# A change to a kernel

A Trainium2 kernel in raw Bass. Each change is traced through the code before it is run; then its result is given, and at the end why.

## The inputs

From the reference program:

~~~python
kernel_name = 'mk_decoder_preln_d4_seqx_r8_1fc3be'
~~~

The reference program's inputs, by name, type and shape:

~~~text
x: float32 [4, 256, 256]
ctx_1024: float32 [4, 256, 128]
fside_BxS2xS2_0: float32 [4, 256, 256]
fside_BxSx2_0: float32 [4, 256, 2]
L0_attn_norm_w: float32 [256]
L0_attn_in_proj_w: float32 [6448, 256]
L0_attn_conv_w: float32 [3072, 4]
L0_attn_conv_b: float32 [3072]
L0_attn_dt_bias: float32 [48]
L0_attn_A_log: float32 [48]
L0_attn_D_param: float32 [48]
L0_attn_inner_norm_w: float32 [3072]
L0_attn_out_proj_w: float32 [256, 3072]
L0_attn_conv_state: float32 [1, 3072, 3]
L0_attn_ssm_state: float32 [1, 48, 128, 64]
L0_xattn_Wq: float32 [128, 128]
L0_xattn_bq: float32 [128]
L0_xattn_Wk: float32 [128, 128]
L0_xattn_bk: float32 [128]
L0_ffn_gate_w: float32 [256, 64]
L0_ffn_gate_proj: float32 [64, 256, 96]
L0_ffn_up_proj: float32 [64, 256, 96]
L0_ffn_down_proj: float32 [64, 96, 256]
L1_attn_Wq: float32 [256, 256]
L1_attn_bq: float32 [256]
L1_attn_Wk: float32 [256, 256]
L1_attn_bk: float32 [256]
L1_attn_Wv: float32 [256, 256]
L1_attn_bv: float32 [256]
L1_attn_Wo: float32 [256, 256]
L1_attn_bo: float32 [256]
L1_xattn_in_proj_w: float32 [256, 128]
L1_xattn_conv_w: float32 [256, 4]
L1_xattn_conv_b: float32 [256]
L1_xattn_x_proj_w: float32 [40, 256]
L1_xattn_dt_proj_w: float32 [256, 8]
L1_xattn_dt_proj_b: float32 [256]
L1_xattn_A_log: float32 [256, 16]
L1_xattn_D: float32 [256]
L1_ffn_weight: float32 [256, 256]
L1_ffn_bias: float32 [256]
L2_attn_Wq: float32 [256, 256]
L2_attn_Wk: float32 [64, 256]
L2_attn_Wv: float32 [64, 256]
L2_attn_Wo: float32 [256, 256]
L2_ffn_w_r: float32 [256]
L2_ffn_b_r: float32 []
L2_ffn_w1: float32 [256, 1024]
L2_ffn_b1: float32 [1024]
L2_ffn_w2: float32 [1024, 256]
L2_ffn_b2: float32 [256]
L3_attn_W_in: float32 [8224, 256]
L3_attn_W_out: float32 [256, 2048]
L3_attn_gamma: float32 [2048]
L3_attn_beta: float32 [2048]
L3_attn_D: float32 [32, 64]
L3_xattn_Wq: float32 [256, 256]
L3_xattn_Wkv: float32 [128, 512]
L3_xattn_Wout: float32 [256, 256]
L3_xattn_bout: float32 [256]
L3_ffn_wg: float32 [256, 8]
L3_ffn_w1: float32 [8, 128, 256]
L3_ffn_w2: float32 [8, 256, 128]
~~~

## The kernel

This version passes the check below. Parts that the changes do not touch are left out, as marked.

~~~python
from contextlib import ExitStack
import numpy as np
import concourse.bass as bass
from concourse import mybir
F32 = mybir.dt.float32
BF16 = mybir.dt.bfloat16
ALU = mybir.AluOpType
ACT = mybir.ActivationFunctionType
AX = mybir.AxisListType.X
P = 128
B = 4
S = 256
D = 256
KT = D // P
ST = S // P
NT = B * ST
CTX = 128
# ... lines 18 to 24 left out
class Stage:
    def __init__(self, nc, name):
        self.nc, self.name, self.stack, self.sems = nc, name, ExitStack(), []
# ... lines 28 to 34 left out
    def sbuf(self, name, shape, dtype=F32):
        return self.stack.enter_context(self.nc.sbuf_tensor(f"{self.name}_{name}", shape, dtype))
    def psum(self, name, shape, dtype=F32):
        return self.stack.enter_context(self.nc.psum_tensor(f"{self.name}_{name}", shape, dtype))
# ... lines 39 to 49 left out
    def link(instruction):
        count[0] += 1
        instruction.then_inc(sem, 1)
        engine.wait_ge(sem, count[0])
        return instruction
# ... lines 55 to 60 left out
def normalize(nc, g, loads=(), rms=False, early=None):
# ... lines 62 to 70 left out
        v_chain, var_ready, a_chain, rstd_ready, xn_ready, transposed, copied, added = st.sem(
            "v_chain", "var_ready", "a_chain", "rstd_ready", "xn_ready", "transposed", "copied", "added")
# ... lines 73 to 156 left out
def mamba2(nc, g):
    res, xT, ident, identb, maskT = g["res"], g["xT"], g["ident"], g["identb"], g["maskT"]
    I = g["in"]
    with Stage(nc, "l0w") as wst:
        w_in = wst.sbuf("w_in", [P, KT, 2 * L0_I + 2 * L0_N + L0_H])
        w_out = wst.sbuf("w_out", [P, L0_J, D])
        h0 = wst.sbuf("h0", [P, L0_I])
        chan = wst.sbuf("chan", [P, L0_J, 10])
        heads = wst.sbuf("heads", [L0_H, 2])
# ... lines 166 to 172 left out
            exp_done = st.sem("exp_done")
# ... lines 174 to 506 left out
def row3(rows, h, groups, n=3):
    at = 32 * (h % groups)
    return rows[at:at + n, h // groups, :]
def log_decays(nc, outs, rowsL, rowsR, heads, groups, identb, maskT, last_rows=()):
# ... lines 511 to 518 left out
        last = nc.tensor.matmul(out.rearrange("p (n c) -> p n c", c=P)[:, 0:3:2, :], identb[:, :],
                                maskT[:, None, :].broadcast_to([P, 2, P]), start=False, stop=True)
    return last
def context_mix(nc, g):
    res, xT, I = g["res"], g["xT"], g["in"]
    with Stage(nc, "l0xw") as wst:
        w = wst.sbuf("w", [CTX, 2, CTX])
        bias = wst.sbuf("bias", [CTX, 2])
        normalize(nc, g, [(w[:, :, :], I["l0x_w"]), (bias[:, :], I["l0x_b"]), (g["ctxT"][:, :, :], I["ctxT"])])
        with Stage(nc, "l0x") as st:
# ... lines 529 to 539 left out
            with st.block() as block:
# ... lines 541 to 576 left out
                def _(act):
                    for b in range(B + 1):
# ... lines 579 to 591 left out
                        if b < B:
# ... lines 593 to 595 left out
                            for n in range(KT):
                                nc.scalar.activation(att[:, b % 2, n, :], pE[:, b % 2, n, :], ACT.Exp,
                                                     bias=small[:, b % 2, 0, n:n + 1],
                                                     accum_out=small[:, b % 2, 1, n:n + 1]).then_inc(att_done, 1)
                @block.vector
                def _(dve):
                    link = in_order(dve, v_chain)
                    for b in range(B + 1):
# ... lines 604 to 612 left out
                        if b >= 1:
                            dve.wait_ge(mixed, b)
                            now = res4(res)[:, b - 1, :, :]
# ... lines 616 to 618 left out
def mixture(nc, g):
    res, xT, I = g["res"], g["xT"], g["in"]
    TOK = B * S
    with Stage(nc, "moe") as wst:
# ... lines 623 to 626 left out
        with Stage(nc, "moer") as st:
# ... lines 628 to 633 left out
            loaded, logits, v_chain, shifted, exp_done = st.sem("loaded", "logits", "v_chain", "shifted", "exp_done")
# ... lines 635 to 680 left out
        with nc.Fori(0, MOE_E // MOE_UNROLL) as turn, Stage(nc, "moee") as st:
            R, U = MOE_RING, MOE_UNROLL
            LAG = 3
# ... lines 684 to 704 left out
            (cast, wt_ready, g_done, u_done, g_read, u_read, exp_done, one_plus, ln_done, inv_done, gated, h_done,
             o_done, o_act, o_dve, used) = st.sem(
                "cast", "wt_ready", "g_done", "u_done", "g_read", "u_read", "exp_done", "one_plus", "ln_done",
                "inv_done", "gated", "h_done", "o_done", "o_act", "o_dve", "used")
            with st.block() as block:
# ... lines 710 to 764 left out
                def _(act):
                    nc.scalar.preload_act_table_set(EXP_LN)
                    for e in range(U + LAG):
                        if e < U:
# ... lines 769 to 774 left out
                            nc.scalar.activation(ex[:, e % 4, :], gb[:, e % 4, :], ACT.Exp,
                                                 scale=-1.0).then_inc(exp_done, 1)
                        if e >= LAG:
                            i = e - LAG
                            act.wait_ge(o_done, i + 1)
                            if i >= 2:
                                act.wait_ge(used, i - 1)
# ... lines 782 to 784 left out
                        if 1 <= e <= U:
# ... lines 786 to 791 left out
                            nc.scalar.activation(ex[:, i % 4, :], lx[:, i % 2, :], ACT.Exp,
                                                 scale=-1.0).then_inc(inv_done, 1)
                @block.vector
                def _(dve):
                    dve.wait_ge(wt_ready, 1)
                    for e in range(U + LAG):
                        if e < U:
# ... lines 799 to 803 left out
                            dve.wait_ge(exp_done, e + 1)
                            nc.vector.tensor_scalar(ex[:, e % 4, :], ex[:, e % 4, :], 1.0, MOE_BIG, ALU.add,
                                                    ALU.min).then_inc(one_plus, 1)
                        if e >= LAG:
# ... lines 808 to 812 left out
                            for t in range(NT):
# ... lines 814 to 817 left out
                                if i >= 1 and t == 0:
                                    dve.wait_ge(used, i)
# ... lines 820 to 822 left out
                            last.then_inc(used, 1)
# ... lines 824 to 837 left out
TOK = B * S
HALF = TOK // 2
PAIRS = ((0, 0), (0, 1), (1, 0), (1, 1), (0, 2), (2, 0))
def split3(nc, link, c, r, parts):
    link(nc.vector.tensor_copy(parts[0], c))
    link(nc.vector.tensor_tensor(r, c, parts[0], ALU.subtract))
# ... lines 844 to 851 stand in the diff
        qf = st.sbuf("qf", [P, 2, HALF])
        t1 = st.sbuf("t1", [P, HALF])
        rest = st.sbuf("rest", [P, HALF])
        parts = st.sbuf("parts", [P, 2, 3, HALF], BF16)
# ... lines 856 to 858 left out
        proj, taken, qf_done, split_done, v_chain, v_proj, v_done = st.sem(
            "proj", "taken", "qf_done", "split_done", "v_chain", "v_proj", "v_done")
        sent = st.sem("sent0", "sent1")
        def srcs(src, k, cols):
            return src[:, k, cols] if src.shape[1] > 1 else src[:, 0, cols]
# ... lines 864 to 870 stand in the diff
                    for weight, ps in ((w, pm), (ws, pw)):
                        if weight is None:
                            continue
                        kts = weight.shape[1]
# ... lines 875 to 878 left out
                for t in range(NT):
                    if t >= 2:
                        pe.wait_ge(v_done, t - 1)
                    kts = vw.shape[1]
                    for k in range(kts):
                        last = nc.tensor.matmul(pv[:, t % 2, 0:heads * hd], srcs(vsrc, k, slice(t * P, (t + 1) * P)),
                                                vw[:, k, :], start=(k == 0), stop=(k == kts - 1))
# ... lines 886 to 893 stand in the diff
                            act.wait_ge(split_done, u - 1)
                        nc.scalar.activation(qf[0:width, u % 2, :], pm[0:width, u % 2, :], ACT.Identity,
                                             bias=0.0 if bias is None else bias).then_inc(taken, 1)
                if vb is None:
                    for t in range(NT):
                        act.wait_ge(v_proj, t + 1)
                        nc.scalar.copy(vaug[:, t, :, 0:hd], pv[:, t % 2, 0:heads * hd].rearrange(
                            "p (h d) -> p h d", d=hd)).then_inc(v_done, 1)
# ... lines 902 to 911 stand in the diff
                        dve.wait_ge(proj, u + 1)
                        def table(a):
                            if a.shape[1] == S:
                                return a[0:width, None, :].broadcast_to([width, HALF // S, S])
                            return a[0:width, half * HALF:(half + 1) * HALF].rearrange("p (b s) -> p b s", s=S)
                        def by_s(a):
                            return a.rearrange("p (b s) -> p b s", s=S)
                        link(nc.vector.tensor_tensor(by_s(t1[0:width, :]), by_s(pm[0:width, u % 2, :]),
                                                     table(tables[0]), ALU.mult))
                        nc.vector.tensor_tensor(by_s(now), by_s(pw[0:width, u % 2, :]),
                                                table(tables[1]), ALU.mult).then_inc(taken, 1)
                        dve.wait_ge(taken, u + 1)
                        link(nc.vector.tensor_tensor(now, now, t1[0:width, :], ALU.add))
# ... lines 925 to 931 stand in the diff
                    for t in range(NT):
                        dve.wait_ge(v_proj, t + 1)
                        nc.vector.tensor_tensor(
                            vaug[:, t, :, 0:hd], pv[:, t % 2, 0:heads * hd].rearrange("p (h d) -> p h d", d=hd),
# ... lines 936 to 962 stand in the diff
        mrest = st.sbuf("mrest", [H, S])
        mparts = st.sbuf("mparts", [H, 2, 3, S], BF16)
        ex = st.sbuf("ex", [P, XR, ST, S])
        quad = st.sbuf("quad", [P, 2, S])
# ... lines 967 to 969 left out
        pA = st.psum("pA", [P, 2, 2, S])
        pS = st.psum("pS", [P, 2, ST, S])
        pV = st.psum("pV", [P, 2, 512])
        pX = st.psum("pX", [P, 512])
        pE = st.psum("pE", [P, 512])
# ... lines 975 to 983 stand in the diff
            return P if causal and t == 0 else S
        def quad_at(j, lag):
            q = (j - lag) // 4
            return q if (j - lag) % 4 == 0 and 0 <= q < B * NQ else None
        def batch_at(j, lag):
            u = (j - lag) // H
            return u if (j - lag) % H == 0 and 0 <= u < B else None
        with st.block() as block:
            @block.sync
            def _(sp):
                def load_stacks(u, *stacks, part=slice(0, 1), of=1):
# ... lines 995 to 1016 stand in the diff
                for u in range(B):
                    if u >= 2:
                        pool.wait_ge(used, (u - 1) * NQ)
                    nc.gpsimd.tensor_copy(vb[:, u % 2, :, :, 0:HD + 1], vaug[:, u * ST:(u + 1) * ST, :, :]
                                          ).then_inc(v_in, 1)
            @block.tensor
            def _(pe):
                def first_scores(at):
                    u, n = at // H, at % H
                    t, pair = n // (H // 2), n % (H // 2)
                    if n == 0:
                        pe.wait_ge(q_in[u], 16 * (6 if u < RING else 12))
                        pe.wait_ge(k_in[u], 16 * (7 if u < RING else 12))
                    if at >= 2:
# ... lines 1031 to 1038 stand in the diff
                    last.then_inc(scored, 1)
                def shifted_scores(at):
                    u, h = at // H, at % H
                    if h == 0:
                        pe.wait_ge(m_rows[u], 16 * 3)
                    if at >= 2:
                        pe.wait_ge(exp_done, at - 1)
# ... lines 1046 to 1052 left out
                    last.then_inc(scored2, 1)
                def outputs(at):
                    u, q = at // NQ, at % NQ
                    if q == 0:
                        pe.wait_ge(v_in, u + 1)
                    pe.wait_ge(exp_done, 4 * (at + 1))
                    if at >= 2:
                        pe.wait_ge(quad_copied, at - 1)
# ... lines 1061 to 1066 left out
                    last.then_inc(used, 1)
                def turn_quad(at):
                    pe.wait_ge(quad_copied, at + 1)
# ... lines 1070 to 1074 left out
                    last.then_inc(quad_turned, 1)
                def turn_max(u):
                    pe.wait_ge(maxed, (u + 1) * H)
                    if u >= 2:
                        pe.wait_ge(added, u - 1)
                    for t in range(ST):
                        last = nc.tensor.transpose(pE[0:H, t * P:(t + 1) * P], negm[:, u % 2, t, :], ident[:, :])
# ... lines 1082 to 1088 stand in the diff
                                                       o[:, u % 2, t, k * P:(k + 1) * P], ident[:, :])
                    last.then_inc(turned, 1)
                def project(u):
                    pe.wait_ge(oT_done, u + 1)
                    for t in range(ST):
# ... lines 1094 to 1097 left out
                for i in STEPS:
# ... lines 1099 to 1108 left out
                        turn_max(batch_at(i, H + MAX_AT))
                    if batch_at(j, O_AT) is not None:
                        turn_o(batch_at(j, O_AT))
                    if batch_at(j, PROJ_AT) is not None:
                        project(batch_at(j, PROJ_AT))
# ... lines 1114 to 1121 stand in the diff
                        act.wait_ge(scored2, at + 1)
                        if at >= XR and at % 4 == 0:
                            act.wait_ge(used, (at - XR) // 4 + 1)
                        if causal:
                            nc.scalar.activation(ex[:, at % XR, 0, :], pS[:, at % 2, 0, :], ACT.Exp, scale=scale)
                            nc.scalar.activation(ex[:, at % XR, 1, P:S], pS[:, at % 2, 1, P:S], ACT.Exp,
                                                 scale=scale).then_inc(exp_done, 1)
                        else:
                            nc.scalar.activation(ex[:, at % XR, :, :], pS[:, at % 2, :, :], ACT.Exp,
                                                 scale=scale).then_inc(exp_done, 1)
                    q = quad_at(at, OUT_AT + 1)
                    if q is not None:
                        act.wait_ge(used, q + 1)
# ... lines 1135 to 1140 stand in the diff
                        if u >= 1:
                            act.wait_ge(outp, u)
                        nc.scalar.copy(oT[:, :, :], pE[:, :].rearrange("p (k q) -> p k q", k=KT)).then_inc(oT_done, 1)
            @block.vector
            def _(dve):
                link = in_order(dve, v_chain)
                def maximum(at):
                    u, n = at // H, at % H
                    t, pair = n // (H // 2), n % (H // 2)
                    dve.wait_ge(scored, at + 1)
                    nc.vector.tensor_reduce(negm[:, u % 2, t, 2 * pair:2 * pair + 2], pA[:, at % 2, :, 0:keys(t)],
                                            AX, ALU.max, negate=True).then_inc(maxed, 1)
                def normalized(at):
                    u, q = at // NQ, at % NQ
                    dve.wait_ge(quad_turned, at + 1)
                    heads = pX[:, 0:ST * P].rearrange("p (t h d) -> p t h d", t=ST, h=4)
                    link(nc.vector.reciprocal(rden[:, at % 2, :, :], heads[:, :, :, HD]))
                    for t in range(ST):
                        last = nc.vector.tensor_tensor(
# ... lines 1160 to 1172 stand in the diff
                        now = res4(res)[:, u, t, :]
                        proj = pE[:, t * D:(t + 1) * D]
                        if b_out is None:
                            last = nc.vector.tensor_tensor(now, now, proj, ALU.add)
                        else:
                            link(nc.vector.tensor_tensor(o[:, u % 2, t, :], b_out[:, :], proj, ALU.add))
                            last = nc.vector.tensor_tensor(now, now, o[:, u % 2, t, :], ALU.add)
                    last.then_inc(added, 1)
                for i in STEPS:
                    j = i - LAG
                    if i < N:
# ... lines 1184 to 1191 stand in the diff
    I, xT = g["in"], g["xT"]
    H, HD = 16, 16
    src = xT[:, :, :, :].rearrange("p k b s -> p k (b s)")
    with Stage(nc, "l1") as st:
        w = st.sbuf("w", [P, KT, 4, D])
        bias = st.sbuf("bias", [P, 2, KT])
# ... lines 1198 to 1208 stand in the diff
    KD = NKV * HD
# ... lines 1210 to 1227 stand in the diff
    src = xT[:, :, :, :].rearrange("p k b s -> p k (b s)")
    csrc = g["ctxT"][:, :, :].rearrange("p (k b) s -> p k (b s)", k=1)
    with Stage(nc, "l3x") as st:
        w = st.sbuf("w", [P, KT, 3, D])
        wk = st.sbuf("wk", [P, 1, 3, D])
# ... lines 1233 to 1249 stand in the diff
PI_C = float(np.float32(TWO_PI - PI_A - PI_B))
ROUND = 12582912.0
def axial_tables(nc, g, rope):
    I = g["in"]
    with Stage(nc, "axial") as st:
        pos = st.sbuf("pos", [P, TOK])
        meta = st.sbuf("meta", [P, 2])
        ang = st.sbuf("ang", [P, TOK])
        turns = st.sbuf("turns", [P, TOK])
        loaded, v_chain, ready, sine = st.sem("loaded", "v_chain", "ready", "sine")
        with st.block() as block:
            @block.sync
            def _(sp):
                sp.dma_start(pos[:, :], I["l3x_pos"]).then_inc(loaded, 16)
                sp.dma_start(meta[:, :], I["l3x_meta"]).then_inc(loaded, 16)
# ... lines 1265 to 1286 left out
            def _(act):
                for n in range(2):
                    act.wait_ge(ready, n + 1)
                    nc.scalar.activation(rope[:, n, :], rope[:, n, :], ACT.Sin).then_inc(sine, 1)
# ... lines 1291 to 1293 left out
def mamba1(nc, g):
    res, xn, I = g["res"], g["xn"], g["in"]
    with Stage(nc, "m1w") as wst:
# ... lines 1297 to 1303 left out
        with Stage(nc, "m1p") as st:
            exp_done = st.sem("exp_done")
            with st.block() as block:
                @block.scalar
                def _(act):
                    nc.scalar.activation(a[:, :, :], a[:, :, :], ACT.Exp).then_inc(exp_done, 1)
                @block.vector
                def _(dve):
                    dve.wait_ge(exp_done, 1)
# ... lines 1313 to 1317 left out
        with Stage(nc, "m1a") as st:
# ... lines 1319 to 1324 left out
            (proj, zeroed, raw_done, conv_done, v_chain, gate_sig, sig_done, u_done, xd_proj, xd_done, dt_proj, a_chain,
             soft_done, sent) = st.sem("proj", "zeroed", "raw_done", "conv_done", "v_chain", "gate_sig", "sig_done",
                                       "u_done", "xd_proj", "xd_done", "dt_proj", "a_chain", "soft_done", "sent")
            with st.block() as block:
# ... lines 1329 to 1353 left out
                def _(act):
# ... lines 1355 to 1367 left out
                    for n in range(M1_ET):
                        act.wait_ge(dt_proj, n + 1)
                        nc.scalar.activation(soft[:, 0, n, :], px[:, n, :, :].rearrange("p a s -> p (a s)"),
                                             ACT.Identity, bias=chan[:, n, 5:6]).then_inc(a_chain, 1)
# ... lines 1372 to 1374 left out
                        nc.scalar.activation(soft[:, 2, n, :], soft[:, 1, n, :], ACT.Exp,
                                             scale=-1.0).then_inc(a_chain, 1)
                        act.wait_ge(a_chain, 3 * n + 3)
                        nc.scalar.activation(soft[:, 3, n, :], soft[:, 2, n, :], ACT.Ln,
                                             bias=1.0).then_inc(soft_done, 1)
# ... lines 1380 to 1413 left out
        with Stage(nc, "m1b") as st:
            CH, NCH, R = M1_CH, M1_N // M1_CH, 3
# ... lines 1416 to 1427 left out
            units = [(b, n, c) for b in range(B) for n in range(M1_ET) for c in range(NCH)]
            READ_AT, TURN_AT, ADD_AT = 1, 2, 4
            with st.block() as block:
# ... lines 1431 to 1459 left out
                def _(dve):
# ... lines 1461 to 1471 left out
                    def add(b):
                        dve.wait_ge(turned, b + 1)
                        now = res4(res)[:, b, :, :]
# ... lines 1475 to 1514 left out
    res, xT, I = g["res"], g["xT"], g["in"]
    with Stage(nc, "l1fw") as wst:
        w = wst.sbuf("w", [P, KT, D])
        bias = wst.sbuf("bias", [P, D])
# ... lines 1519 to 1571 left out
    res, xT, I = g["res"], g["xT"], g["in"]
# ... lines 1573 to 1579 left out
        before = wst.sbuf("before", [P, ST, S])
# ... lines 1581 to 1672 left out
    res, xT, I = g["res"], g["xT"], g["in"]
# ... lines 1674 to 1782 left out
        rows = st.sbuf("rows", [P, 3, G4])
# ... lines 1784 to 1791 left out
        tiles = pt[:, :].rearrange("p (n c) -> p n c", n=G4)
        po = pt[:, 0:G * ST * O].rearrange("p (n c) -> p n c", c=O)
        (v_chain, ratio, a_chain, guess, scaled, turned, q_done, q_turned, qT_done, wbc_done, wrow_ps, wrow_done,
         outp, stepped) = st.sem("v_chain", "ratio", "a_chain", "guess", "scaled", "turned", "q_done", "q_turned",
# ... lines 1796 to 1890 left out
    res, xT, I = g["res"], g["xT"], g["in"]
# ... lines 1892 to 1935 left out
def mamba3(nc, g, before=None):
    I = g["in"]
    with Stage(nc, "l3w") as wst:
        w_in = wst.sbuf("w_in", [P, KT, 4 * L3_I + L3_H])
        w_out = wst.sbuf("w_out", [P, L3_J, D + 1])
# ... lines 1941 to 1945 left out
        rows = [(rowsL[:, :, :], I["ones_rows"][0:38]), (rowsR[:, :, :], I["ones_rows"][0:38])]
        if before is None:
            normalize(nc, g, weights + rows)
        else:
            early = nc.alloc_semaphore("l3_early", num=SEM_EARLY)
# ... lines 1951 to 1964 left out
def mamba3_heads(nc, g, name, m):
# ... lines 1966 to 1970 left out
    with Stage(nc, name) as st:
# ... lines 1972 to 1983 left out
        py = st.psum("py", [P, 512])
# ... lines 1985 to 1989 left out
        with st.block() as block:
# ... lines 1991 to 2042 left out
            def _(act):
                for j in range(L3_J):
# ... lines 2045 to 2056 left out
                    nc.scalar.activation(sig[:, j % 2, :], pz[:, 0:S], ACT.Tanh,
                                         scale=0.5).then_inc(sig_done, 1)
# ... lines 2059 to 2061 left out
                    nc.scalar.activation(xd[:, j % 2, :], ptr[:, 0:S], ACT.Copy,
                                         scale=chan[:, j, 0:1]).then_inc(xd_done, 1)
# ... lines 2064 to 2070 left out
            def _(dve):
                for j in range(L3_J + 2):
                    if j < L3_J:
# ... lines 2074 to 2079 left out
                        dve.wait_ge(exp_done, j + 1)
# ... lines 2081 to 2105 left out
def mamba3_ends(nc, g, name, m, end, start):
    res, xT = g["res"], g["xT"]
    w_in, w_out, gw, rowsL, rowsR = m["w_in"], m["w_out"], m["gw"], m["rowsL"], m["rowsR"]
    xin, xtok, yz, squares = m["xin"], m["xtok"], m["yz"], m["squares"]
    XC, ZC, BC, CC, AC = L3_COLS
    NQ = L3_I // 512
    with Stage(nc, name) as st:
# ... lines 2113 to 2127 left out
        with st.block() as block:
# ... lines 2129 to 2133 left out
            def _(pe):
# ... lines 2135 to 2140 left out
                if end is not None:
                    for t in range(ST):
# ... lines 2143 to 2146 left out
                        nc.tensor.matmul(pq[:, t, 0:1], squares[:, cols], g["ones"][:, 0:1],
                                         start=True, stop=True).then_inc(used, 1)
# ... lines 2149 to 2164 left out
            def _(act):
# ... lines 2166 to 2168 left out
                if end is not None:
# ... lines 2170 to 2172 left out
                    nc.scalar.activation(small[:, 5, :], small[:, 4, :], ACT.Exp, scale=-0.5).then_inc(guess, 1)
# ... lines 2174 to 2179 left out
            def _(dve):
# ... lines 2181 to 2187 left out
                if end is not None:
                    dve.wait_ge(used, ST)
# ... lines 2190 to 2192 left out
                    nc.vector.tensor_tensor(small[:, 3, :], small[:, 1, :], small[:, 2, :],
                                            ALU.subtract).then_inc(var_ready, 1)
# ... lines 2195 to 2222 left out
            def _(sp):
                if start is not None:
                    sp.wait_ge(split_done, 1)
                    for q in range(L3_G):
                        for n in range(3):
                            at = 32 * q + n
                            of = slice(q, L3_H, L3_G)
                            sp.dma_start(rowsR[at:at + 1, :, :], cs[of, n, :]).then_inc(rows, 16)
                            sp.dma_start(rowsL[at + 3:at + 4, :, :], cs[of, 3 + n, :]).then_inc(rows, 16)
                    sp.wait_ge(rows, 16 * 6 * L3_G)
STAGES = {0: mamba2, 1: context_mix, 2: mixture, 3: causal_attention, 4: mamba1, 5: ternary, 6: rotary_attention,
          7: quant_experts, 8: half_tokens, 9: mamba3, 10: positional_cross, 11: top_experts}
def lay_out(inputs):
    bf16 = mybir.dt.np(BF16)
    v = {k: np.asarray(a) for k, a in inputs.items()}
    def tiles(a):
# ... lines 2239 to 2245 stand in the diff
        "identb": np.eye(P, dtype=np.float32).astype(bf16),
        "maskT": np.where(i[:, None] > i[None, :], NEG, 0.0).astype(bf16),
        "mask": np.where(i[:, None] < i[None, :], NEG, 0.0).astype(bf16),
        "ones_rows": np.ones((70, HQ, S), bf16),
# ... lines 2250 to 2257 left out
        "ctxT": np.ascontiguousarray(v["ctx_1024"].transpose(2, 0, 1)),
        "l0x_w": np.stack([v["L0_xattn_Wq"].T, v["L0_xattn_Wk"].T], axis=1),
        "l0x_b": np.stack([v["L0_xattn_bq"], v["L0_xattn_bk"]], axis=1),
        "moe_gate": tiles(v["L0_ffn_gate_w"]),
        "moe_up": np.ascontiguousarray(np.concatenate([v["L0_ffn_gate_proj"], v["L0_ffn_up_proj"]], axis=2)
# ... lines 2263 to 2289 stand in the diff
    o["m1_chan"] = tiles(np.concatenate([v["L1_xattn_conv_w"], v["L1_xattn_conv_b"][:, None],
                                         v["L1_xattn_dt_proj_b"][:, None], v["L1_xattn_D"][:, None]], axis=1))
    o["m1_a_log"] = tiles(v["L1_xattn_A_log"])
    o["l1f_w"] = tiles(v["L1_ffn_weight"])
# ... lines 2294 to 2320 left out
def build(nc, I, out, stages=range(12)):
    ctx = ExitStack()
    g = {"in": I}
    def sbuf(name, shape, dtype=F32):
        return ctx.enter_context(nc.sbuf_tensor(name, shape, dtype))
    with ctx:
        g["bc_rows"] = nc.dram_tensor("bc_rows", (2 * M1_N, B * S), F32, kind="Internal").ap()
        g["score_row"] = nc.dram_tensor("score_row", (1, B * S), F32, kind="Internal").ap()
        g["parts"] = [nc.dram_tensor(f"parts_{n}", (3, D, B * S), BF16, kind="Internal").ap() for n in "qk"]
# ... lines 2330 to 2368 left out
def kernel(**inputs):
# ... lines 2370 to 2373 left out
    I = {name: nc.dram_tensor(f"in_{name}", a.shape, mybir.dt.from_np(a.dtype), kind="ExternalInput").ap()
# ... lines 2375 to 2379 left out
~~~

## The check

Each version is built for the chip and then run in the instruction-level simulator with its race detector on. The run must end, and the outputs must be finite and agree with the reference within bounds. A version can fail by a data race, a semaphore race, a deadlock, NaN or inf, wrong values, a read of memory that it has not written, or a refusal by the build. The simulator fills memory that was never written with NaN and refuses most reads of bytes that still belong to an earlier tile.

## Change 1, to the kernel above

~~~diff
--- before.py
+++ after.py
@@ -844,8 +844,14 @@
     link(nc.vector.tensor_copy(parts[1], r))
     link(nc.vector.tensor_tensor(r, r, parts[1], ALU.subtract))
     return nc.vector.tensor_copy(parts[2], r)
-def project_heads(nc, g, name, items, v, tables=None):
+def head_parts(parts, H, HD):
+    rows = min(P, H * HD)
+    tiles = H * HD // rows
+    flat = parts.rearrange("n w t -> n (w t)")[:, 0:H * HD * TOK]
+    return flat.rearrange("n (b f w t) -> n b f w t", b=B, f=tiles, w=rows)
+def project_heads(nc, g, name, items, v, stacks):
     units = [(item, half) for item in items for half in range(2)]
+    rotary = items[0][3] is not None
     vw, vb, vsrc, vaug = v
     heads, hd = vaug.shape[2], vaug.shape[3] - 1
     with Stage(nc, name) as st:
@@ -864,7 +870,7 @@
         with st.block() as block:
             @block.tensor
             def _(pe):
-                for u, ((w, ws, bias, src, out), half) in enumerate(units):
+                for u, ((w, ws, bias, tables, src, out), half) in enumerate(units):
                     cols = slice(half * HALF, (half + 1) * HALF)
                     if u >= 2:
                         pe.wait_ge(taken, u - 1)
@@ -886,8 +892,8 @@
                     last.then_inc(v_proj, 1)
             @block.scalar
             def _(act):
-                if tables is None:
-                    for u, ((w, ws, bias, src, out), half) in enumerate(units):
+                if not rotary:
+                    for u, ((w, ws, bias, tables, src, out), half) in enumerate(units):
                         width = w.shape[2]
                         act.wait_ge(proj, u + 1)
                         if u >= 2:
@@ -902,10 +908,12 @@
             @block.gpsimd
             def _(pool):
                 nc.gpsimd.memset(vaug[:, :, :, hd:hd + 1], 1.0)
+                for stack in stacks:
+                    nc.gpsimd.memset(stack[:, :, :, :].bitcast(F32), 0.0)
             @block.vector
             def _(dve):
                 link = in_order(dve, v_chain)
-                for u, ((w, ws, bias, src, out), half) in enumerate(units):
+                for u, ((w, ws, bias, tables, src, out), half) in enumerate(units):
                     width = w.shape[2]
                     now = qf[0:width, u % 2, :]
                     if tables is not None:
@@ -925,7 +933,7 @@
                     else:
                         dve.wait_ge(taken, u + 1)
                     if u >= 2:
-                        dve.wait_ge(sent[u % 2], 16 * (u // 2))
+                        dve.wait_ge(sent[u % 2], 32 * (u // 2))
                     split3(nc, link, now, rest[0:width, :],
                            [parts[0:width, u % 2, n, :] for n in range(3)]).then_inc(split_done, 1)
                 if vb is not None:
@@ -936,27 +944,31 @@
                             vb.rearrange("p (h d) -> p h d", d=hd), ALU.add).then_inc(v_done, 1)
             @block.sync
             def _(sp):
-                for u, ((w, ws, bias, src, out), half) in enumerate(units):
+                for u, ((w, ws, bias, tables, src, out), half) in enumerate(units):
                     width = w.shape[2]
                     sp.wait_ge(split_done, u + 1)
-                    sp.dma_start(out[:, :, half * HALF:(half + 1) * HALF].rearrange("n w t -> w n t"),
-                                 parts[0:width, u % 2, :, :]).then_inc(sent[u % 2], 16)
-                sp.wait_ge(sent[0], 16 * ((len(units) + 1) // 2))
-                sp.wait_ge(sent[1], 16 * (len(units) // 2))
-def attend(nc, g, name, H, HD, NKV, causal, scale, qparts, kparts, vaug, w_out, b_out):
+                    for e in range(2):
+                        sp.dma_start(out[:, 2 * half + e, :, :].rearrange("n w t -> w n t"),
+                                     parts[0:width, u % 2, :, e * S:(e + 1) * S]).then_inc(sent[u % 2], 16)
+                sp.wait_ge(sent[0], 32 * ((len(units) + 1) // 2))
+                sp.wait_ge(sent[1], 32 * (len(units) // 2))
+def head_stacks(st, H, NKV):
+    ring = B if H + NKV <= 40 else 3
+    return st.sbuf("qs", [P, ring, H, S], BF16), st.sbuf("ks", [P, ring, NKV, S], BF16)
+def attend(nc, g, name, H, HD, NKV, causal, scale, qparts, kparts, stacks, vaug, w_out, b_out):
     res, ident, identb = g["res"], g["ident"], g["identb"]
     R6 = 6 * HD
-    RING = B if H + NKV <= 40 else 3
+    qs, ks = stacks
+    RING = qs.shape[1]
+    KR = 96
     REP = H // NKV
     NQ = H // 4
     XR = 8
     N = B * H
-    LAG = H + 8
+    LAG = H + (10 if H > 16 else 8)
     OUT_AT, TURN_AT, NORM_AT = 5, 8, 9
-    MAX_AT, O_AT, PROJ_AT, ADD_AT = 1, H + 6, H + 7, H + 8
+    MAX_AT, ROWS_AT, O_AT, PROJ_AT, ADD_AT = 1, 7, H + 6, H + 7, H + 8
     with Stage(nc, name) as st:
-        qs = st.sbuf("qs", [R6 + 3, RING, H, S], BF16)
-        ks = st.sbuf("ks", [R6 + 3, RING, NKV, S], BF16)
         vb = st.sbuf("vb", [P, 2, ST, NKV, 32])
         negm = st.sbuf("negm", [P, 2, ST, H])
         mT = st.sbuf("mT", [H, 2, S])
@@ -975,9 +987,9 @@
         k_in = st.sem(*[f"k_in{u}" for u in range(B)])
         q_in = st.sem(*[f"q_in{u}" for u in range(B)])
         m_rows = st.sem(*[f"m_rows{u}" for u in range(B)])
-        (v_in, scored, maxed, m_turned, v_chain, m_split, scored2, exp_done, used, quad_copied, quad_turned,
+        (v_in, scored, maxed, m_turned, m_taken, v_chain, m_split, scored2, exp_done, used, quad_copied, quad_turned,
          norm, turned, oT_done, outp, added) = st.sem(
-            "v_in", "scored", "maxed", "m_turned", "v_chain", "m_split", "scored2", "exp_done", "used",
+            "v_in", "scored", "maxed", "m_turned", "m_taken", "v_chain", "m_split", "scored2", "exp_done", "used",
             "quad_copied", "quad_turned", "norm", "turned", "oT_done", "outp", "added")
         STEPS = range(LAG + N + ADD_AT - H + 1)
         def keys(t):
@@ -995,22 +1007,19 @@
                     for c in range(len(PAIRS)):
                         rows = slice(c * HD, (c + 1) * HD)
                         for stack, parts, at, into in stacks:
-                            n = stack.shape[2] // of
-                            heads = slice(part.start * n, part.stop * n)
-                            sp.dma_start(stack[rows, u % RING, heads, :],
-                                         parts[PAIRS[c][at]].rearrange("(h d) (b t) -> b d h t", d=HD, b=B)[u, :, heads, :]
-                                         ).then_inc(into[u], 16)
+                            n, f = stack.shape[2] // of, parts.shape[2] // of
+                            tiles = slice(part.start * f, part.stop * f)
+                            sp.dma_start(
+                                stack[rows, u % RING, part.start * n:part.stop * n, :].rearrange(
+                                    "d (f h) t -> d f (h t)", f=f),
+                                parts[PAIRS[c][at], u, tiles, :, :].rearrange("f (d h) t -> d f (h t)", d=HD)
+                            ).then_inc(into[u], 16)
                 for u in range(RING):
                     load_stacks(u, (ks, kparts, 1, k_in), *(((qs, qparts, 0, q_in),) if u else ()))
-                    sp.dma_start(ks[R6:R6 + 3, u, :, :], g["in"]["ones_rows2"][:, 0:NKV, :]).then_inc(k_in[u], 16)
-                for u in range(B):
-                    sp.wait_ge(m_split, u + 1)
-                    for n in range(3):
-                        sp.dma_start(qs[R6 + n:R6 + n + 1, u % RING, :, :], mparts[:, u % 2, n, :]
-                                     ).then_inc(m_rows[u], 16)
-                    if RING < B and u < 2:
-                        sp.wait_ge(used, (u + 1) * NQ // 2)
-                        load_stacks(RING, (ks, kparts, 1, k_in), (qs, qparts, 0, q_in), part=slice(u, u + 1), of=2)
+                    sp.dma_start(ks[KR:KR + 3, u, :, :], g["in"]["ones_rows2"][:, 0:NKV, :]).then_inc(k_in[u], 16)
+                for u in range(2 if RING < B else 0):
+                    sp.wait_ge(used, (u + 1) * NQ // 2)
+                    load_stacks(RING, (ks, kparts, 1, k_in), (qs, qparts, 0, q_in), part=slice(u, u + 1), of=2)
             @block.gpsimd
             def _(pool):
                 nc.gpsimd.memset(vb[:, :, :, :, HD + 1:], 0.0)
@@ -1031,8 +1040,8 @@
                         pe.wait_ge(maxed, at - 1)
                     for e in range(2):
                         h = 2 * pair + e
-                        last = nc.tensor.matmul(pA[:, at % 2, e, 0:keys(t)], qs[0:R6, u % RING, h, t * P:(t + 1) * P],
-                                                ks[0:R6, u % RING, h // REP, 0:keys(t)], start=True, stop=not causal)
+                        last = nc.tensor.matmul(pA[:, at % 2, e, 0:keys(t)], qs[0:KR, u % RING, h, t * P:(t + 1) * P],
+                                                ks[0:KR, u % RING, h // REP, 0:keys(t)], start=True, stop=not causal)
                         if causal:
                             last = nc.tensor.matmul(pA[:, at % 2, e, t * P:(t + 1) * P], identb[:, :],
                                                     g["mask"][:, :], start=False, stop=True)
@@ -1082,7 +1091,7 @@
                     last.then_inc(m_turned, 1)
                 def turn_o(u):
                     pe.wait_ge(norm, (u + 1) * NQ)
-                    pe.wait_ge(m_split, min(u + 2, B))
+                    pe.wait_ge(m_taken, 5 * min(u + 1, B - 1) + 1)
                     for k in range(KT):
                         for t in range(ST):
                             last = nc.tensor.transpose(pE[:, k * S + t * P:k * S + (t + 1) * P],
@@ -1114,8 +1123,8 @@
             @block.scalar
             def _(act):
                 for c, (qa, ka) in enumerate(PAIRS):
-                    act.dma_start(qs[c * HD:(c + 1) * HD, 0, :, :],
-                                  qparts[qa].rearrange("(h d) (b t) -> b d h t", d=HD, b=B)[0]).then_inc(q_in[0], 16)
+                    act.dma_start(qs[c * HD:(c + 1) * HD, 0, :, :].rearrange("d (f h) t -> d f (h t)", f=qparts.shape[2]),
+                                  qparts[qa, 0, :, :, :].rearrange("f (d h) t -> d f (h t)", d=HD)).then_inc(q_in[0], 16)
                 for i in STEPS:
                     at = i - LAG
                     if 0 <= at < N:
@@ -1135,6 +1144,12 @@
                         if q >= 2:
                             act.wait_ge(quad_turned, q - 1)
                         nc.scalar.copy(quad[:, q % 2, :], pV[:, q % 2, 0:S]).then_inc(quad_copied, 1)
+                    u = batch_at(i, H + ROWS_AT)
+                    if u is not None:
+                        act.wait_ge(m_split, u + 1)
+                        for n in range(3):
+                            act.dma_start(qs[KR + n:KR + n + 1, u % RING, :, :], mparts[:, u % 2, n, :]
+                                          ).then_inc(m_rows[u], 16)
                     u = batch_at(at, O_AT)
                     if u is not None:
                         act.wait_ge(turned, u + 1)
@@ -1160,13 +1175,29 @@
                             o[:, u % 2, t, 4 * q * HD:4 * (q + 1) * HD].rearrange("p (h d) -> p h d", h=4),
                             heads[:, t, :, 0:HD], rden[:, at % 2, t, :, None].broadcast_to([P, 4, HD]), ALU.mult)
                     last.then_inc(norm, 1)
-                def split_max(u):
-                    dve.wait_ge(m_turned, u + 1)
-                    link(nc.vector.tensor_copy(mT[:, u % 2, :], pE[0:H, 0:S]))
-                    if u >= 2:
-                        dve.wait_ge(m_rows[u - 2], 16 * 3)
-                    split3(nc, link, mT[:, u % 2, :], mrest[:, :], [mparts[:, u % 2, i, :] for i in range(3)]
-                           ).then_inc(m_split, 1)
+                def split_max(u, step):
+                    now, parts = mT[:, u % 2, :], mparts[:, u % 2, :, :]
+                    if step == 0:
+                        dve.wait_ge(m_turned, u + 1)
+                        nc.vector.tensor_copy(now, pE[0:H, 0:S]).then_inc(m_taken, 1)
+                    elif step == 1:
+                        if u >= 2:
+                            dve.wait_ge(m_rows[u - 2], 16 * 3)
+                        dve.wait_ge(m_taken, 5 * u + 1)
+                        nc.vector.tensor_copy(parts[:, 0, :], now).then_inc(m_taken, 1)
+                    elif step == 2:
+                        dve.wait_ge(m_taken, 5 * u + 2)
+                        nc.vector.tensor_tensor(mrest[:, :], now, parts[:, 0, :], ALU.subtract).then_inc(m_taken, 1)
+                    elif step == 3:
+                        dve.wait_ge(m_taken, 5 * u + 3)
+                        nc.vector.tensor_copy(parts[:, 1, :], mrest[:, :]).then_inc(m_taken, 1)
+                    elif step == 4:
+                        dve.wait_ge(m_taken, 5 * u + 4)
+                        nc.vector.tensor_tensor(mrest[:, :], mrest[:, :], parts[:, 1, :], ALU.subtract
+                                                ).then_inc(m_taken, 1)
+                    else:
+                        dve.wait_ge(m_taken, 5 * u + 5)
+                        nc.vector.tensor_copy(parts[:, 2, :], mrest[:, :]).then_inc(m_split, 1)
                 def residual(u):
                     dve.wait_ge(outp, u + 1)
                     for t in range(ST):
@@ -1184,8 +1215,9 @@
                         maximum(i)
                     if quad_at(j, NORM_AT) is not None:
                         normalized(quad_at(j, NORM_AT))
-                    if batch_at(i, H + MAX_AT) is not None:
-                        split_max(batch_at(i, H + MAX_AT))
+                    for step in range(6):
+                        if batch_at(i, H + MAX_AT + step) is not None:
+                            split_max(batch_at(i, H + MAX_AT + step), step)
                     if batch_at(j, ADD_AT) is not None:
                         residual(batch_at(j, ADD_AT))
 def causal_attention(nc, g):
@@ -1198,11 +1230,12 @@
         rows = st.sbuf("rows", [P, 2, D])
         vaug = st.sbuf("vaug", [P, NT, H, HD + 1])
         normalize(nc, g, [(w[:, :, :, :], I["l1_w"]), (bias[:, :, :], I["l1_b"]), (rows[:, :, :], I["l1_rows"])])
-        parts = g["parts"]
-        items = [(w[:, :, n, f * P:(f + 1) * P], None, bias[:, n, f:f + 1], src, parts[n][:, f * P:(f + 1) * P, :])
+        stacks = head_stacks(st, H, H)
+        parts = [head_parts(g["parts"][n], H, HD) for n in range(2)]
+        items = [(w[:, :, n, f * P:(f + 1) * P], None, bias[:, n, f:f + 1], None, src, parts[n][:, :, f, :, :])
                  for n in range(2) for f in range(KT)]
-        project_heads(nc, g, "l1p", items, (w[:, :, 2, :], rows[:, 0, :], src, vaug))
-        attend(nc, g, "l1a", H, HD, H, True, HD ** -0.5, parts[0], parts[1], vaug, w[:, :, 3, :], rows[:, 1, :])
+        project_heads(nc, g, "l1p", items, (w[:, :, 2, :], rows[:, 0, :], src, vaug), stacks)
+        attend(nc, g, "l1a", H, HD, H, True, HD ** -0.5, parts[0], parts[1], stacks, vaug, w[:, :, 3, :], rows[:, 1, :])
 def rotary_attention(nc, g):
     I, xT = g["in"], g["xT"]
     H, HD, NKV = 32, 8, 8
@@ -1210,18 +1243,18 @@
     src = xT[:, :, :, :].rearrange("p k b s -> p k (b s)")
     with Stage(nc, "l2") as st:
         w = st.sbuf("w", [P, KT, 3 * D + 3 * KD])
-        rope = st.sbuf("rope", [P, 2, S])
+        rope = st.sbuf("rope", [P, 2, 2, S])
         vaug = st.sbuf("vaug", [P, NT, NKV, HD + 1])
-        normalize(nc, g, [(w[:, :, :], I["l2_w"]), (rope[:, :, :], I["l2_rope"])])
-        parts = g["parts"]
+        normalize(nc, g, [(w[:, :, :], I["l2_w"]), (rope[:, :, :, :], I["l2_rope"])])
+        stacks = head_stacks(st, H, NKV)
+        parts = [head_parts(g["parts"][0], H, HD), head_parts(g["parts"][1], NKV, HD)]
         k0 = 3 * D
-        items = [(w[:, :, f * P:(f + 1) * P], w[:, :, D + f * P:D + (f + 1) * P], None, src,
-                  parts[0][:, f * P:(f + 1) * P, :]) for f in range(KT)]
-        items.append((w[:, :, k0:k0 + KD], w[:, :, k0 + KD:k0 + 2 * KD], None, src, parts[1][:, 0:KD, :]))
-        project_heads(nc, g, "l2p", items, (w[:, :, k0 + 2 * KD:k0 + 3 * KD], None, src, vaug),
-                      tables=(rope[:, 0, :], rope[:, 1, :]))
-        attend(nc, g, "l2a", H, HD, NKV, False, HD ** -0.5, parts[0], parts[1][:, 0:KD, :], vaug,
-               w[:, :, 2 * D:3 * D], None)
+        items = [(w[:, :, f * P:(f + 1) * P], w[:, :, D + f * P:D + (f + 1) * P], None,
+                  (rope[:, 0, 0, :], rope[:, 0, 1, :]), src, parts[0][:, :, f, :, :]) for f in range(KT)]
+        items.append((w[:, :, k0:k0 + KD], w[:, :, k0 + KD:k0 + 2 * KD], None, (rope[:, 1, 0, :], rope[:, 1, 1, :]), src,
+                      parts[1][:, :, 0, :, :]))
+        project_heads(nc, g, "l2p", items, (w[:, :, k0 + 2 * KD:k0 + 3 * KD], None, src, vaug), stacks)
+        attend(nc, g, "l2a", H, HD, NKV, False, HD ** -0.5, parts[0], parts[1], stacks, vaug, w[:, :, 2 * D:3 * D], None)
 def positional_cross(nc, g):
     I, xT = g["in"], g["xT"]
     H, HD = 32, 8
@@ -1233,17 +1266,18 @@
         rows = st.sbuf("rows", [P, D])
         vaug = st.sbuf("vaug", [P, NT, H, HD + 1])
         normalize(nc, g, [(w[:, :, :, :], I["l3x_w"]), (wk[:, :, :, :], I["l3x_wk"]), (rows[:, :], I["l3x_row"])])
-        parts = g["parts"]
+        stacks = head_stacks(st, H, H)
+        parts = [head_parts(g["parts"][n], H, HD) for n in range(2)]
         with Stage(nc, "l3xr") as rt:
             rope = rt.sbuf("rope", [P, 2, TOK])
             axial_tables(nc, g, rope)
-            items = [(w[:, :, 0, f * P:(f + 1) * P], w[:, :, 1, f * P:(f + 1) * P], None, src,
-                      parts[0][:, f * P:(f + 1) * P, :]) for f in range(KT)]
-            items += [(wk[:, :, 0, f * P:(f + 1) * P], wk[:, :, 1, f * P:(f + 1) * P], None, csrc,
-                       parts[1][:, f * P:(f + 1) * P, :]) for f in range(KT)]
-            project_heads(nc, g, "l3xp", items, (wk[:, :, 2, :], None, csrc, vaug),
-                          tables=(rope[:, 0, :], rope[:, 1, :]))
-        attend(nc, g, "l3xa", H, HD, H, False, HD ** -0.5, parts[0], parts[1], vaug, w[:, :, 2, :], rows[:, :])
+            tables = (rope[:, 0, :], rope[:, 1, :])
+            items = [(w[:, :, 0, f * P:(f + 1) * P], w[:, :, 1, f * P:(f + 1) * P], None, tables, src,
+                      parts[0][:, :, f, :, :]) for f in range(KT)]
+            items += [(wk[:, :, 0, f * P:(f + 1) * P], wk[:, :, 1, f * P:(f + 1) * P], None, tables, csrc,
+                       parts[1][:, :, f, :, :]) for f in range(KT)]
+            project_heads(nc, g, "l3xp", items, (wk[:, :, 2, :], None, csrc, vaug), stacks)
+        attend(nc, g, "l3xa", H, HD, H, False, HD ** -0.5, parts[0], parts[1], stacks, vaug, w[:, :, 2, :], rows[:, :])
 TWO_PI = 6.283185307179586
 PI_A = 6.28125
 PI_B = float(np.float32(np.round((TWO_PI - PI_A) * 2 ** 21) / 2 ** 21))
@@ -2239,7 +2273,13 @@
         return np.ascontiguousarray(a.reshape(-1, P, *a.shape[1:]).swapaxes(0, 1))
     def col(a):
         return tiles(a)
+    def by_dim(heads, hd):
+        n = min(P // hd, heads)
+        at = np.arange(heads * hd).reshape(heads // n, n, hd)
+        return at.swapaxes(1, 2).reshape(-1)
     i = np.arange(P)
+    l1_at, l2_q, l2_k = by_dim(16, 16), by_dim(32, 8), by_dim(8, 8)
+    l1_order = {"q": l1_at, "k": l1_at, "v": np.arange(D), "o": np.arange(D)}
     o = {
         "x": np.ascontiguousarray(v["x"]),
         "ident": np.eye(P, dtype=np.float32),
@@ -2263,27 +2303,29 @@
                                        .reshape(MOE_E, KT, P, 2 * MOE_F).swapaxes(1, 2)),
         "moe_down": np.ascontiguousarray(v["L0_ffn_down_proj"]),
         "ones_rows2": np.ones((3, 32, S), bf16),
-        "l1_w": tiles(np.stack([v["L1_attn_W" + n].T for n in "qkvo"], axis=1)),
-        "l1_b": np.ascontiguousarray(np.stack([col(v["L1_attn_bq"]), col(v["L1_attn_bk"])], axis=1)),
+        "l1_w": tiles(np.stack([v["L1_attn_W" + n][l1_order[n]].T for n in "qkvo"], axis=1)),
+        "l1_b": np.ascontiguousarray(np.stack([col(v["L1_attn_bq"][l1_at]), col(v["L1_attn_bk"][l1_at])], axis=1)),
         "l1_rows": np.ascontiguousarray(np.broadcast_to(np.stack([v["L1_attn_bv"], v["L1_attn_bo"]]), (P, 2, D))),
     }
     swap = (np.arange(D) // 8) * 8 + (np.arange(D) + 4) % 8
     wq, wk = v["L2_attn_Wq"], v["L2_attn_Wk"]
-    o["l2_w"] = tiles(np.concatenate([wq, wq[swap], v["L2_attn_Wo"], wk, wk[swap[:64]], v["L2_attn_Wv"]]).T)
+    o["l2_w"] = tiles(np.concatenate([wq[l2_q], wq[swap][l2_q], v["L2_attn_Wo"], wk[l2_k], wk[swap[:64]][l2_k],
+                                      v["L2_attn_Wv"]]).T)
     inv = (1.0 / np.float32(10000.0) ** (np.arange(0, 4, dtype=np.float32) / np.float32(4))).astype(np.float32)
     ang = (np.arange(S, dtype=np.float32)[:, None] * inv[None, :]).astype(np.float32)
-    d = i % 8
+    d = np.stack([l2_q[i] % 8, l2_k[i % 64] % 8])
     o["l2_rope"] = np.ascontiguousarray(np.stack(
-        [np.cos(ang)[:, d % 4].T, np.sin(ang)[:, d % 4].T * np.where(d < 4, -1, 1)[:, None]], axis=1)
+        [np.cos(ang)[:, d % 4], np.sin(ang)[:, d % 4] * np.where(d < 4, -1, 1)]).transpose(3, 2, 0, 1)
     ).astype(np.float32)
     near = np.arange(D) ^ 1
     wq, (wk, wv) = v["L3_xattn_Wq"], np.split(v["L3_xattn_Wkv"], 2, axis=1)
-    o["l3x_w"] = tiles(np.stack([wq, wq[:, near], v["L3_xattn_Wout"]], axis=1))
-    o["l3x_wk"] = np.ascontiguousarray(np.stack([wk, wk[:, near], wv], axis=1))[:, None]
+    o["l3x_w"] = tiles(np.stack([wq[:, l2_q], wq[:, near][:, l2_q], v["L3_xattn_Wout"]], axis=1))
+    o["l3x_wk"] = np.ascontiguousarray(np.stack([wk[:, l2_q], wk[:, near][:, l2_q], wv], axis=1))[:, None]
     o["l3x_row"] = np.ascontiguousarray(np.broadcast_to(v["L3_xattn_bout"], (P, D)))
-    o["l3x_pos"] = np.ascontiguousarray(v["fside_BxSx2_0"].reshape(B * S, 2).T[(i % 8) // 4])
+    d = l2_q[i] % 8
+    o["l3x_pos"] = np.ascontiguousarray(v["fside_BxSx2_0"].reshape(B * S, 2).T[d // 4])
     freq = np.float32(10000.0) ** (-np.arange(2, dtype=np.float32) / np.float32(2))
-    o["l3x_meta"] = np.stack([freq[(i // 2) % 2], np.where(i % 2, 1.0, -1.0)], axis=1).astype(np.float32)
+    o["l3x_meta"] = np.stack([freq[(d // 2) % 2], np.where(d % 2, 1.0, -1.0)], axis=1).astype(np.float32)
     o["m1_w_in"] = np.ascontiguousarray(v["L1_xattn_in_proj_w"].T)
     o["m1_w_x"] = tiles(v["L1_xattn_x_proj_w"].T)
     o["m1_w_dt"] = np.ascontiguousarray(v["L1_xattn_dt_proj_w"].T)
~~~

### Trace

1. Hunks in order.
- `head_parts` views the DRAM `parts` as n, b, f, w, t. `project_heads` gains `stacks`, and `tables` moves into each item.
- The Pool block adds a memset of both stacks.
- `sent` counts 32 per unit, from two DMAs per unit.
- `head_stacks` allocates `qs`/`ks` in the outer stage with P rows. `KR = 96` replaces `R6` in the printed uses. `LAG` becomes 42 for H=32, and `ROWS_AT` is 7.
- A new semaphore `m_taken` appears. `load_stacks` is rewritten, and the sync queue loses the max-row DMAs to ACT.
- First scores use rows 0:96. `turn_o` waits on `m_taken`. `split_max` is cut into six steps.
- The callers and the host weights, biases and rope tables are permuted.

2. DRAM view. `g["parts"]` is (3, 256, 1024).
- Layer 1 (H=16, HD=16): rows 128, tiles 2, t = 262144/(4·2·128) = 256.
- Layer 2 k (8 heads of 8): rows 64, tiles 1, slice 65536, t = 65536/(4·64) = 256.
- The writer uses `out[:, 2 * half + e, :, :]` as w, n, t against `parts[0:width, u % 2, :, e * S:(e + 1) * S]`: [128,3,256] on both sides. Half 1, e=1 gives batch 3, tokens 768..1023, which matches the (b s) columns.

3. Slot reuse of the SBUF `parts`. Unit 2 waits `sent[0]` ≥ 32, and both DMAs of unit 0 give 32. Unit 7 waits `sent[1]` ≥ 96, which is units 1, 3 and 5. The end waits are 128 and 128 for 8 units, and 96 and 96 for 6. Could a partial count satisfy a wait? The slot's next DMAs are issued only after `split_done`, which itself follows that wait, so only full totals reach the threshold.

4. Loads. The source `"f (d h) t -> d f (h t)"` with d=16 gives h=8, shape [16,2,2048]. The destination `"d (f h) t"` with f=2 gives [16,2,2048].
- Layer 2 k: f=1, h=8, [8,1,2048] on both sides.
- Layer 3 with `of=2`: n=16, f=1, tiles 0:1 and then 1:2, [8,1,4096] on both sides.
- The destination's partitions are dim 0 alone, as the Trainium skill's SBUF page demands; later dims stay inside a row.

5. Does the feature order match? `by_dim(16,16)` reshapes to (2,8,16) and swaps to (2,16,8), so position w = d·8+h holds feature (8f+h)·16+d. The load reads d outer, h inner. `by_dim(32,8)` gives d·16+h and `by_dim(8,8)` gives d·8+h. Weights, swapped weights and `l1_b` use the same index; v and o stay unpermuted, and `vaug` is still (h d). The order agrees.

6. Rope tables. `d` is (2,128): i//16 for q, and (i%64)//8 for k. The stack is (2,S,2,128); `transpose(3,2,0,1)` gives (128, q/k, cos/sin, S), matching `rope[:, 0, 0, :]` and the tile [P,2,2,S]. The sign `np.where(d < 4, -1, 1)` broadcasts over S. `table` sees shape[1] = 256 = S. For layer 3, `l2_q[i] % 8` repeats identically for tile f=1, so one table serves both. Pos and meta use the same `d`.

7. Who writes rows 48..95 and 99..127 for HD=8? `nc.gpsimd.memset(stack[:, :, :, :].bitcast(F32), 0.0)` covers all 128 partitions; 256 bf16 become 128 words, and zero is the same bits. Pool writes SBUF, which is legal. It carries no semaphore, and the loads come in the next stage's block. The block's ending is in unprinted lines. The printed hand-over of `vaug`, whose last `v_done` no printed line waits for before Pool reads it in `attend`, rests on that ending as well. This stays a small residue.

8. Score operands. First scores read rows 0:96, and the max DMAs write 96:99, so they are disjoint. With zeros in 48..95 the sum is unchanged. Shifted scores stand in left-out lines, so whether they read all rows or `0:R6 + 3` is not visible. For HD=16 both cover 96..98. For HD=8 the narrow form would omit the max, which changes no softmax ratio unless exp overflows or underflows.

9. Space. Layer 3 stacks are 2·3·32·256·2 = 96 KiB, which `attend` already held. They now also coexist with the projection (about 14 KiB) and `rope` plus axial (about 20 KiB). `attend` adds `vb` 16 KiB, `ex` 16 KiB and more, so its peak remains the larger one.

10. `split_max` counts. For u, steps 0..4 raise `m_taken` to 5u+1..5u+5, and the waits are 5u+1..5u+5 before steps 1..5. For u=0 step 5 waits 5; for u=3 it waits 20. Only DVE increments. Steps run at i = H+1+uH through H+6+uH, never overlapping since H ≥ 16. `mT` reuse follows step 3's wait on step 2. Is `mrest` free when u+1 writes it at step 2? For H=16, u=1 that is i=35. DVE has already waited `quad_turned` ≥ 1 at i=33, which goes through PE's `m_rows[0]` wait, the ACT DMA and `m_split`. So the read is finished. H=32: 51 against 67.

11. Max-row DMAs on ACT. ACT waits `m_split` ≥ u+1 at i = H+7+uH; DVE makes it at H+6+uH. PE needs `m_rows[u]` at LAG+uH, which is H+8+uH or H+10+uH. Can these close a cycle? At its step H+6+uH, PE has shifted only uH−2 (H=16) or uH−4 (H=32), needing earlier exps. DVE's normalization then needs quads copied by ACT at smaller `at`. `turn_max` needs `maxed` (u+1)·H, done at i = H+uH−1. No cycle.

12. Slot 0 for u=3, ring 3. ACT writes rows 96..98 at i = 135 after `scored2` ≥ 94, and batch 0 ended at 32. Sync reloads heads 0..15 after `used` ≥ 4, and the rest after 8; outputs of quad 7 come at PE step 75, before first scores at 96 wait `q_in[3]` ≥ 192. `mparts` reuse is held by `m_rows[u - 2]` ≥ 48 before step 1.

13. `pE`. `turn_o(0)` now waits `m_taken` ≥ 6, the completed copy of batch 1; for u = 2 and 3 it waits 16. No later step reads `pE`. For H=32, `turn_max` sits at 33, 65, 97, 129, `turn_o` at 80, 112, 144, 176 and the residual at 82, 114, 146, 178. `turn_max(2)` waits `added` ≥ 1 from 82; `turn_max(3)` waits 2 from 114. `turn_max(1)` waits `maxed` 2H, issued by DVE after step 1 waited for step 0's copy. All hold.

14. Weighing: no fault was found in the printed lines. The riskiest new access is the ACT max-row write into a slot that PE has read; `act.wait_ge(scored2, at + 1)` together with `act.wait_ge(m_split, u + 1)` closes it. What remains is the unprinted shifted-score operand and the block end after the memset. The forecast is a pass.

Verdict before the run: it passes the check (chance of passing: 83 in 100).

### Result

The version passed the check. It also gave the right result on a Trainium2 chip.

## Why change 1 passed

A near version deadlocked:

~~~text
DeadlockException: Deadlock detected!
simulate(): machine quiescent with 43 timeline(s) still parked — deadlock:
  core 0 I-6192: parked on SemWait { wait: SyncWait { sync_type: semaphore, id: 131, ant_name: Some("l1a_used"), wait_mode: sem_ge_imm, wait_value: Some(8), wait_reg: None }, receive_overhead_ns: 35 }
  core 0 I-6650: parked on SemWait { wait: SyncWait { sync_type: semaphore, id: 138, ant_name: Some("l1a_added"), wait_mode: sem_ge_imm, wait_value: Some(1), wait_reg: None }, receive_overhead_ns: 29 }
  core 0 I-7234: parked on SemWait { wait: SyncWait { sync_type: semaphore, id: 129, ant_name: Some("l1a_scored2"), wait_mode: sem_ge_imm, wait
~~~

From that version to this one:

~~~diff
--- before.py
+++ after.py
@@ -966,5 +966,5 @@
     XR = 8
     N = B * H
-    LAG = H + 10
+    LAG = H + (10 if H > 16 else 8)
     OUT_AT, TURN_AT, NORM_AT = 5, 8, 9
     MAX_AT, ROWS_AT, O_AT, PROJ_AT, ADD_AT = 1, 7, H + 6, H + 7, H + 8
~~~

The tight place is `LAG` in `attend` for layer 1, where H is 16. `pE` is shared, so `turn_max` holds `if u >= 2: pe.wait_ge(added, u - 1)`. Batch 2's maxima are turned at PE step H + 1 + 2H = 49, and that needs `added` at 1.

`added` comes from `residual(0)`, which waits for `outp` from `project(0)`. With `LAG = H + (10 if H > 16 else 8)`, LAG is 24. `project(0)` falls at 23 + 24 = 47 and `residual(0)` at 48, both before 49.

The near version had `LAG = H + 10`, so 26. `project(0)` then falls at 49 and `residual(0)` at 50. Within a PE step `turn_max` is written before `project`, so PE waits for `added` before issuing the work that leads to it. This fits the message's `l1a_added` at 1. The wait on `l1a_used` at 8 is likely Pool, whose copy for u = 3 waits for (3 - 1) * 4 = 8. The `l1a_scored2` wait is likely ACT. Both wait on a stopped PE.

For H = 32 a LAG of 42 is safe: `project(0)` at 81, `residual(0)` at 82, `turn_max(2)` at 97. The rule comes from the code: an in-order engine must not wait for a result of an instruction written later on itself.

The trace in hindsight. The forecast was right, though the deciding margin was not counted. Step 13 came closest: it found the `added` wait but listed the steps for H = 32 only (97 against 82). For H = 16 they are 49 against 48, and the near version broke there. Step 11 ended "No cycle" after weighing only `maxed` for `turn_max`; its conclusion is true of this version, but it left out the `added` wait. 

Steps 7 and 8 rested on left-out lines: the end of the block after the memset, and the operand of the shifted scores. The pass settles that neither fails the check. The separate report of a right result on the chip is evidence for that run there.

To carry over. When a change moves the lag of a software-pipelined loop, recompute for every head count the step at which each buffer-reuse wait is issued and the step of the work that meets it. Include the order within one step on the same engine.
